# A change to a kernel

A Trainium2 kernel in raw Bass. Each change is traced through the code before it is run; then its result is given, and at the end why.

## The inputs

From the reference program:

~~~python
kernel_name = 'mk_decoder_postln_d1_seqx_r4_99ec3c'
~~~

The reference program's inputs, by name, type and shape:

~~~text
x: float32 [4, 1024, 256]
ctx_768: float32 [4, 64, 192]
mask_BxS2_bf1: bool [4, 64]
L0_attn_norm1_w: float32 [256]
L0_attn_norm2_w: float32 [256]
L0_attn_in_proj_w: float32 [1024, 256]
L0_attn_in_proj_b: float32 [1024]
L0_attn_conv_w: float32 [512, 1, 4]
L0_attn_conv_b: float32 [512]
L0_attn_x_proj_w: float32 [96, 512]
L0_attn_dt_proj_w: float32 [512, 64]
L0_attn_dt_proj_b: float32 [512]
L0_attn_A_log: float32 [512, 16]
L0_attn_D_ssm: float32 [512]
L0_attn_out_proj_w: float32 [256, 512]
L0_attn_out_proj_b: float32 [256]
L0_attn_proj_write_w: float32 [256, 256]
L0_attn_proj_read_w: float32 [256, 256]
L0_attn_decay: float32 []
L0_xattn_Wq: float32 [256, 256]
L0_xattn_Wk: float32 [192, 256]
L0_xattn_Wv: float32 [192, 256]
L0_xattn_Wo: float32 [256, 256]
L0_ffn_Wg: float32 [256, 8]
L0_ffn_bg: float32 [8]
L0_ffn_W1: float32 [8, 256, 1024]
L0_ffn_b1: float32 [8, 1024]
L0_ffn_W2: float32 [8, 1024, 256]
L0_ffn_b2: float32 [8, 256]
L0_ffn_gamma: float32 [256]
L0_ffn_beta: float32 [256]
~~~

## The kernel

This version passes the check below. Parts that the changes do not touch are left out, as marked.

~~~python
from contextlib import ExitStack
import numpy as np
import concourse.bass as bass
from concourse import mybir
ALU = mybir.AluOpType
ACT = mybir.ActivationFunctionType
AX = mybir.AxisListType
F32 = mybir.dt.float32
BF16 = mybir.dt.bfloat16
I32 = mybir.dt.int32
U32 = mybir.dt.uint32
U8 = mybir.dt.uint8
# ... lines 13 to 27 left out
def decoder_layer(nc, x, ctxT, ctx_mask, norm1_w, norm2_w, in_wT, in_b, conv_w, conv_b, xp_wT, dt_wT, dt_b,
# ... lines 29 to 32 left out
    NS = A_log.shape[2]
# ... lines 34 to 41 left out
    KD = D // P
    KI = DI // P
    HALF = T // 2
    JT = HALF // P
# ... lines 46 to 73 left out
    with ExitStack() as ctx:
# ... lines 75 to 79 left out
        psD = ctx.enter_context(nc.psum_tensor("psD", [P, RING, BANK], F32))
        c_dram = nc.dram_tensor("c_dram", (2 * B * 2 * NS, T // 2), F32, kind="Internal").ap()
# ... lines 82 to 89 left out
        xp_w_sb = sb("xp_w_sb", [P, KI, R + 2 * NS])
# ... lines 91 to 101 left out
        alog_sb = sb("alog_sb", [P, KI, NS])
        negA = sb("negA", [P, KI, NS])
# ... lines 104 to 120 left out
        bc = sb("bc", [P, 2, JT, 2 * NS])
        carry = sb("carry", [P, 2, NS, KI])
# ... lines 123 to 148 left out
        xnT = by_half(carve(2 * KD * HALF))
        xm = by_ring(carve(KI * HALF))
        xd = carve(HALF)
# ... lines 152 to 239 left out
        bg_full = sem("bg_full")
        bg_by_act, bg_by_dve = sem("bg_by_act"), sem("bg_by_dve")
# ... lines 242 to 259 left out
        small_found = sem("small_found")
        slope_ready = sem("slope_ready")
        cubic_step = sem("cubic_step")
        series_step = sem("series_step")
        gate_ready = sem("gate_ready")
        replaced = sem("replaced")
        dt_ready = sem("dt_ready")
        dtu_ready = sem("dtu_ready")
        b_by_act = sem("b_by_act")
        b_by_pool = sem("b_by_pool")
        da_ready = sem("da_ready")
        dbu_full = sem("dbu_full")
        scanned = sem("scanned")
        c_stored = sem("c_stored")
        c_loaded = [sem(f"c_loaded{q}") for q in range(4)]
        carried = sem("carried")
        c_weighed = sem("c_weighed")
        summed = sem("summed")
        y_kept = sem("y_kept")
        diag_ready = sem("diag_ready")
        xb_ready = sem("xb_ready")
        sum01 = sem("sum01")
        base_ready = sem("base_ready")
        ln_stats = sem("ln_stats")
        ln_done = sem("ln_done")
        blocks_ready = sem("blocks_ready")
        score_max = sem("score_max")
        expo = sem("expo")
        sum_inv = sem("sum_inv")
        route_step = sem("route_step")
        gap_exp = sem("gap_exp")
        routed = sem("routed")
        steps_ready = sem("steps_ready")
        xs_zeroed = sem("xs_zeroed")
        xs_sorted = sem("xs_sorted")
        xs_loaded = sem("xs_loaded")
        w_ready = [sem("w_ready0"), sem("w_ready1")]
        tileT_full = sem("tileT_full")
        tileT_ready = sem("tileT_ready")
        hid_full = sem("hid_full")
        hid_ready = sem("hid_ready")
        gelu_ready = sem("gelu_ready")
        turn_full = sem("turn_full")
        hidT_ready = sem("hidT_ready")
        y_full = sem("y_full")
        y_ready = sem("y_ready")
        y_stored = sem("y_stored")
        picked_in = [sem(f"picked_in{q}") for q in range(B)]
        x2_stored = sem("x2_stored")
        x2_first = sem("x2_first")
        x2_middle = sem("x2_middle")
        eps_ready = sem("eps_ready")
        expert_ready = sem("expert_ready")
        fin_step = sem("fin_step")
        fin_root = sem("fin_root")
        stored = sem("stored")
        waits_passed = sem("waits_passed")
        CONSTS = 10
        CHUNKS = NS * KI
# ... lines 319 to 325 stand in the diff
        XB, NORM, KEEP_Y = 1, 1, 6
        XNT = [3, 4]
        IN = [6, 9, 12, 15]
# ... lines 329 to 345 stand in the diff
        for g0 in range(GROUPS):
            for slot_at in range(-1, ITEMS + 1):
                for r in range(CHUNKS):
                    for name, times, shift, by, later in STAGES:
                        if r in times and 0 <= slot_at + shift < ITEMS:
                            now = (g0 * (ITEMS + 2) + slot_at) * CHUNKS + r
                            assert not drained_by[by] or drained_by[by][-1] <= now + later
                            assert len(bg_jobs) < 2 or bg_jobs[-2][2] <= now + 1
                            drained_by[by].append(now + later)
                            bg_at[name, g0 * ITEMS + slot_at + shift, times.index(r)] = (len(bg_jobs), len(drained_by[by]))
                            bg_jobs.append((by, len(drained_by[by]), now + later))
        def filled(name, i, j):
            return bg_at[name, i, j][0] + 1
        def taken(name, i, j):
            return bg_at[name, i, j][1]
        def bg_bank(name, i, j):
            return FILL_BANKS + bg_at[name, i, j][0] % 2
        def alone(engine):
            engine.sem_inc(waits_passed, 1)
        def chunk(c):
            q, n, f = c // CHUNKS, c % CHUNKS // KI, c % KI
            return q, n, f
        def item_at(p):
            q = p // 2
            return p % 2, q, q // 2, q % 2
        def when(c):
            s, r = divmod(c, CHUNKS)
            items = [q if 0 <= q < ITEMS else None for q in (s - 1, s, s + 1, s + 2)]
            return (r, *items)
        order_d = [("score", 0, 0), ("score", 0, 1), ("score", 1, 0), ("score", 1, 1)]
        order_a = []
        for t in range(TT + 2):
            order_d += [("score", t + 2, n) for n in range(2) if t + 2 < TT]
            order_d += [("out", t - 1, 0)] if 1 <= t <= TT else []
            order_a += [("probs", t, n) for n in range(2) if t < TT]
            order_a += [("heads", t - 2, 0)] if t >= 2 else []
        assert len(order_d) == len(order_a) == 3 * TT
        def score_job(t, n):
            return order_d.index(("score", t, n))
        def out_job(t):
            return order_d.index(("out", t, 0))
        def probs_job(t, n):
            return order_a.index(("probs", t, n))
        def heads_job(t):
            return order_a.index(("heads", t, 0))
        GAP_STEP = NT + 1
        SEL_STEP = GAP_STEP + NT + 4
        FIN_NORM = 3 * TT + 1
        FIN_PER = TT + TT + 2 * FIN_NORM + 3
        batch_order = [0, B - 1] + list(range(1, B - 1))
        turn_order = [(k, 2 * q + half) for q in batch_order for half in range(2) for k in range(KD)]
        assert CH == 2 * B and x2_out.offset == x2[:, NT - TT:NT, :].offset
        block = ctx.enter_context(nc.Block())
        loads = [
            (in_w_sb[:, :, :], in_wT.rearrange("(k p) f -> p k f", p=P)),
            (out_w_sb[:, :, :], out_wT.rearrange("(k p) f -> p k f", p=P)),
            (xp_w_sb[:, :, :], xp_wT.rearrange("(k p) f -> p k f", p=P)),
            (dt_w_sb[:, :], dt_wT),
            (write_w_sb[:, :, :], write_wT.rearrange("(k p) f -> p k f", p=P)),
# ... lines 405 to 409 left out
            (in_b_sb[:, :], in_b),
            (conv_w_sb[:, :, :], conv_w),
            (conv_b_sb[:, :], conv_b),
            (dt_b_sb[:, :], dt_b),
            (d_sb[:, :], D_ssm),
            (alog_sb[:, :, :], A_log),
            (out_b_sb[:, :], out_b.rearrange("(a n) -> a n", a=1).broadcast_to([P, D])),
            (lng[:, 0:1], decay.rearrange("(a n) -> a n", a=1).broadcast_to([P, 1])),
            (mask_u8[:, :, :], ctx_mask.rearrange("(a b) m -> a b m", a=1)),
            (wk_sb[:, :, :], Wk.rearrange("(c p) f -> p c f", p=CP)),
            (wv_sb[:, :, :], Wv.rearrange("(c p) f -> p c f", p=CP)),
            (wg_sb[:, :, :], Wg.rearrange("(k p) f -> p k f", p=P)),
            (bg_sb[:, :], bg.rearrange("(a n) -> a n", a=1).broadcast_to([P, E])),
            (gamma_sb[:, :], gamma.rearrange("(a n) -> a n", a=1).broadcast_to([P, D])),
            (beta_sb[:, :], beta.rearrange("(a n) -> a n", a=1).broadcast_to([P, D])),
        ] + [(ctx_sb[:, :, b, r * M:(r + 1) * M], ctxT[b].rearrange("(c p) m -> p c m", p=CP))
             for b in range(B) for r in range(2)]
        LOADED = 16 * len(loads)
        ZEROED = 16 * (-(-(TILES + 1) // 4) + (TILES - FEWEST) // 4)
        def load_expert(engine, e, r):
            one = bass.ds(e, 1)
            engine.dma_start(w1_sb[:, r, :, :], W1[one].rearrange("a (k p) f -> p (a k) f", p=P)).then_inc(w_ready[r], 16)
            engine.dma_start(w2_sb[:, r, :, :], W2[one].rearrange("a (k p) f -> p (a k) f", p=P)).then_inc(w_ready[r], 16)
            engine.dma_start(b1_sb[:, r, :], b1[one, :].broadcast_to([P, HID])).then_inc(w_ready[r], 16)
            engine.dma_start(b2_sb[:, r, :], b2[one, :].broadcast_to([P, D])).then_inc(w_ready[r], 16)
        def expert_tiles(engine, e):
            return (engine.value_load(bound[0:1, bass.ds(e, 1)], min_val=0, max_val=TILES - 1),
                    engine.value_load(bound[0:1, bass.ds(e + 1, 1)], min_val=2, max_val=TILES))
        @block.sync
        def _(sp):
            sp.sem_inc(x2_stored, 16)
            for u in range(2):
                sp.dma_start(xin[:, u, :, :], x[u].rearrange("(t p) d -> p t d", p=P)).then_inc(x_loaded[u], 16)
            for dst, src in loads[0::2]:
                sp.dma_start(dst, src).then_inc(w_loaded, 16)
            def keep_x2(b):
                sp.wait_ge(ln_done, b * (2 * TT) + 2 * TT)
                sp.dma_start(x2_dram[bass.ds(b * TT, TT)].rearrange("t p d -> p t d"), x2_out).then_inc(x2_stored, 16)
            sp.wait_ge(consts_ready, 1)
            rows = xs_dram.rearrange("(p r) d -> p (r d)", p=P)
            for c in range(-(-(TILES + 1) // 4)):
                lo, hi = c * 4 * D, min((c + 1) * 4 * D, (TILES + 1) * D)
                sp.dma_start(rows[:, lo:hi], zeros[:, 0:hi - lo]).then_inc(xs_zeroed, 16)
            rows = ys_dram[FEWEST * P:TILES * P, :].rearrange("(p r) d -> p (r d)", p=P)
            for c in range((TILES - FEWEST) // 4):
                sp.dma_start(rows[:, c * 4 * D:(c + 1) * 4 * D], zeros[:, :]).then_inc(xs_zeroed, 16)
            def store_c(i):
                sp.wait_ge(bg_by_act, taken("xd", i, 0))
                sp.dma_start(c_dram[i * NS:(i + 1) * NS, :], xd[R + NS:R + 2 * NS, :]).then_inc(c_stored, 16)
            def keep_o2(i, j):
                u, q, m, h = item_at(i % ITEMS)
                sp.wait_ge(bg_by_dve, taken("mo", i, j))
                sp.dma_start(o2_dram[u, h * JT + j], o2_tile[:, j % 2, :]).then_inc(o2_stored[j % 2], 16)
            for g0 in range(GROUPS):
                i0 = g0 * ITEMS
                store_c(i0)
                for v in range(ITEMS * NS):
                    q, n = divmod(v, NS)
# ... lines 468 to 483 stand in the diff
                    b = g0 * 2 + u
                    if u == 0:
                        for r in range(2):
                            sp.wait_ge(o2_stored[r], 16 * (g0 + 1) * ITEMS)
                    else:
                        sp.wait_ge(act_drained, job_a(b - 1, "oT", 2 * KD) + RING)
                        sp.wait_ge(base_ready, b * 2)
                    sp.dma_start(o2, o2_dram[u].rearrange("t p d -> p t d")).then_inc(o2_again, 16)
                    if u == 1:
                        sp.wait_ge(ln_done, b * 2 * TT)
                    sp.dma_start(base, x[b].rearrange("(t p) d -> p t d", p=P)).then_inc(x_again, 16)
                    if u == 1:
                        keep_x2(b - 1)
                    sp.wait_ge(sum01, b + 1)
                    if b + 2 < B:
                        sp.dma_start(xin[:, u, :, :], x[b + 2].rearrange("(t p) d -> p t d", p=P)).then_inc(x_loaded[u], 16)
                if g0 + 1 < GROUPS:
                    keep_x2(g0 * 2 + 1)
            sp.wait_ge(x2_stored, 16 * B)
            sp.wait_ge(ln_done, B * 2 * TT)
            sp.dma_start(x2[:, 0:TT, :], x2_dram[0:TT].rearrange("t p d -> p t d")).then_inc(x2_first, 16)
            sp.dma_start(x2[:, TT:NT - TT, :], x2_dram[TT:NT - TT].rearrange("t p d -> p t d")).then_inc(x2_middle, 16)
            sp.wait_ge(xs_sorted, 16 * 2 * NT)
            sp.wait_ge(routed, 1)
            sp.dma_start(tile_in, xs_dram[0:P, :]).then_inc(xs_loaded, 16)
            tiles = sp.value_load(bound[0:1, E:E + 1], min_val=FEWEST, max_val=TILES)
            with sp.Fori(0, tiles) as i:
                sp.wait_ge(tileT_full, i + 2)
                sp.wait_ge(xs_loaded, i * 16 + 16)
                alone(sp)
                sp.dma_start(tile_in, xs_dram[bass.ds(i * P + P, P), :]).then_inc(xs_loaded, 16)
            out_v = out.rearrange("b (t p) d -> p (b t) d", p=P)
            for q in range(B):
                sp.wait_ge(fin_step, FIN_PER * (q + 1))
                sp.dma_start(out_v[:, q * TT:(q + 1) * TT, :], acc[:, q * TT:(q + 1) * TT, :]).then_inc(stored, 16)
            sp.wait_ge(stored, 16 * B)
        @block.gpsimd
        def _(pool):
            pool.memset(zeros[:, :], 0.0).then_inc(consts_ready, 1)
            pool.memset(ident[:, :], 0.0).then_inc(consts_step, 1)
            pool.memset(ones[:, :], 1.0).then_inc(consts_ready, 1)
            pool.memset(headmask[:, :], 1.0 / float(HD) ** 0.5).then_inc(consts_step, 1)
            pool.memset(pairmask[:, :], 1.0).then_inc(consts_step, 1)
            pool.memset(below[:, :], 1.0).then_inc(consts_step, 1)
            pool.iota(iota_i, pattern=[[1, T]], base=-1, channel_multiplier=-1).then_inc(consts_ready, 1)
            pool.iota(expert_i[:, :], pattern=[[1, E]], base=0, channel_multiplier=0).then_inc(consts_ready, 1)
            pool.wait_ge(consts_step, 4)
            pool.affine_select(out=below[:, :], in_=below[:, :], compare_op=ALU.is_ge, fill=0.0, base=-1,
                               pattern=[[1, P]], channel_multiplier=-1).then_inc(consts_ready, 1)
            pool.affine_select(out=ident[:, :], in_=ident[:, :], compare_op=ALU.not_equal, fill=1.0, base=0,
                               pattern=[[-1, P]], channel_multiplier=1).then_inc(consts_ready, 1)
            pool.affine_select(out=headmask[:, :], in_=headmask[:, :], compare_op=ALU.is_ge, fill=0.0, base=0,
                               pattern=[[-HD, 8]], channel_multiplier=1).then_inc(consts_step, 1)
            pool.wait_ge(consts_step, 5)
            pool.affine_select(out=headmask[:, :], in_=headmask[:, :], compare_op=ALU.is_ge, fill=0.0, base=HD - 1,
                               pattern=[[HD, 8]], channel_multiplier=-1).then_inc(consts_ready, 1)
            pool.affine_select(out=pairmask[:, 0:1], in_=pairmask[:, 0:1], compare_op=ALU.is_ge, fill=0.0,
                               base=M - 1, pattern=[[0, 1]], channel_multiplier=-1).then_inc(consts_ready, 1)
# ... lines 542 to 546 left out
            for g0 in range(GROUPS):
                i0 = g0 * ITEMS
# ... lines 549 to 553 left out
                def normalise(i):
# ... lines 555 to 557 left out
                    else:
                        pool.wait_ge(bg_full, filled("xnT", i - 1, KD - 1))
                    if i - 3 >= i0:
                        pool.wait_ge(bg_full, filled("mo", i - 3, JT - 1))
# ... lines 562 to 571 left out
                def spread_b(v):
                    q, n = divmod(v, NS)
                    i = i0 + q
                    if n == 0:
                        pool.wait_ge(bg_by_act, taken("uT", i, KI - 1))
                        pool.wait_ge(bg_by_act, taken("bcT", i, 0))
# ... lines 578 to 581 left out
                def weigh_c(c):
                    q, n, f = chunk(c)
                    v = c // KI
                    if f == 0:
                        pool.wait_ge(c_loaded[v % C_SLOTS], 16 * (g0 * ITEMS * NS // C_SLOTS + v // C_SLOTS + 1))
                        u, layer_half, m, h = item_at(q)
                        if h == 0:
# ... lines 589 to 592 left out
                            pool.wait_ge(carried, (g0 * 4 + m * 2 + u) * NS + n + 1)
# ... lines 594 to 597 left out
                for c in range(-2 * CHUNKS, RUN + TAIL):
                    r, k, s, p, p2 = when(c)
                    if (c + 6) % KI == 0 and 0 <= (c + 6) // KI < ITEMS * NS:
# ... lines 601 to 603 left out
                    if s is not None and s < 4 and r == XB:
                        add_bias(i0 + s)
                    if p is not None and r == NORM:
                        normalise(i0 + p)
                    if p is not None and r in CUBIC:
                        soften(i0 + p, CUBIC.index(r))
                for u in range(2):
                    b = g0 * 2 + u
                    pool.wait_ge(x_again, b * 16 + 16)
                    if u == 0:
                        pool.wait_ge(bg_by_dve, taken("mo", i0 + ITEMS - 1, JT - 1))
# ... lines 615 to 655 left out
        def _(act):
# ... lines 657 to 672 left out
            def turned(b, stage, dst, scale=None, shift=0, halves_first=True):
                for j in range(2 * KD):
                    k, half = (j % KD, j // KD) if halves_first else (j // 2, j % 2)
                    kw = {} if scale is None else {"scale": scale[:, k:k + 1]}
# ... lines 677 to 681 left out
            for g0 in range(GROUPS):
                i0 = g0 * ITEMS
# ... lines 684 to 686 left out
                def square(i, j):
# ... lines 688 to 691 left out
                    if m == 1:
                        act.wait_ge(bg_by_dve, taken("mo", i - 4, j))
# ... lines 694 to 745 left out
                def spread_b(v, j):
                    q, n = divmod(v, NS)
# ... lines 748 to 763 left out
                for c in range(-2 * CHUNKS, RUN + TAIL):
# ... lines 765 to 767 left out
                    for j in range(JS):
                        if (c + 6 - j) % KI == 0 and 0 <= (c + 6 - j) // KI < ITEMS * NS:
                            spread_b((c + 6 - j) // KI, j)
                    if k is not None and r == KEEP_Y:
                        keep_y(i0 + k)
                    if p2 is not None and r in SQUARE:
                        square(i0 + p2, SQUARE.index(r))
                    if p is not None and r - 1 in XNT:
                        j = XNT.index(r - 1)
                        if j == 0 and p >= 2:
                            act.wait_ge(bg_full, filled("gate", i0 + p - 2, KI - 1))
                        bg_drain("xnT", i0 + p, j, xnT[:, p % 2, j, :], scale=norm_sb[:, p // 4, j:j + 1])
                    if p is not None and r - 1 in IN:
                        last_tap(i0 + p, IN.index(r - 1))
                    if s is not None and r - 1 in GATE:
                        f = GATE.index(r - 1)
                        if f == 0 and s >= 1:
                            act.wait_ge(bg_by_dve, taken("turn", i0 + s - 1, JT - 1))
                        bg_drain("gate", i0 + s, f, gate[:, f, :], ACT.Identity, bias=in_b_sb[:, KI + f:KI + f + 1])
                    if p is not None and r == SILU:
                        silu_conv(i0 + p)
                    if k is not None and r == SILU:
                        silu_gate(i0 + k)
                    if p is not None and r - 1 in XD:
                        i = i0 + p
                        act.wait_ge(c_stored, 16 * i)
                        bg_drain("xd", i, 0, xd[0:R + 2 * NS, :], rows=R + 2 * NS)
                    if p is not None and r - 1 in BCT:
                        i = i0 + p
                        act.wait_ge(bg_full, filled("bcT", i, 0))
                        act.activation(bc[:, p % 2, :, :], psD[:, bg_bank("bcT", i, 0), 0:JT * 2 * NS]
                                       .rearrange("p (t c) -> p t c", t=JT), ACT.Copy).then_inc(bg_by_act, 1)
                    if p is not None and r - 1 in Z:
                        decline(i0 + p, Z.index(r - 1))
                    if p is not None:
                        for f in range(KI):
                            if r == SLOPE[f]:
                                slope(i0 + p, f)
                    if r == LOGS:
                        if p is not None:
                            logarithms(i0 + p)
                        if p2 is not None:
                            log_rms(i0 + p2)
                    if p2 is not None and r == RMS:
                        find_rms(i0 + p2)
                    if p is not None and r - 1 in UT:
                        i, f = i0 + p, UT.index(r - 1)
# ... lines 815 to 877 left out
        def _(pe):
# ... lines 879 to 882 left out
            def turn(b, stage, src, ready=None, first=0):
                for j in range(2 * KD):
                    k, half = j % KD, j // KD
                    if ready is not None and k == 0:
# ... lines 887 to 914 left out
            for g0 in range(GROUPS):
                i0 = g0 * ITEMS
# ... lines 917 to 921 left out
                def turn_y(i, j):
                    pe.wait_ge(y_kept, i * JT + j + 1)
                    claim_bg("turn", i, j)
                    for f in range(KI):
                        mm = pe.transpose(psD[:, bg_bank("turn", i, j), f * P:(f + 1) * P], yT[:, j, f * P:(f + 1) * P], ident[:, :])
                    mm.then_inc(bg_full, 1)
                def leave(i, j):
                    claim_bg("mo", i, j)
                    pe.wait_ge(bg_by_dve, taken("turn", i, j))
                    product(psD[:, bg_bank("mo", i, j), 0:D], [(y[:, j % 2, f, :], out_w_sb[:, f, :]) for f in range(KI)])\
                        .then_inc(bg_full, 1)
                def turn_xn(i, k):
                    pe.wait_ge(normed, (i + 1) * JT)
                    claim_bg("xnT", i, k)
                    for t in range(JT):
                        mm = pe.transpose(psD[:, bg_bank("xnT", i, k), t * P:(t + 1) * P], xn[:, t, k * P:(k + 1) * P], ident[:, :])
                    mm.then_inc(bg_full, 1)
                def project_in(name, i, f, column):
                    pe.wait_ge(bg_by_act, taken("xnT", i, KD - 1))
                    claim_bg(name, i, f)
                    product(psD[:, bg_bank(name, i, f), :],
                            [(in_w_sb[:, k, column * P:(column + 1) * P], xnT[:, i % 2, k, :]) for k in range(KD)])\
                        .then_inc(bg_full, 1)
                def project_x(i):
                    claim_bg("xd", i, 0)
                    for k in range(KI):
                        pe.wait_ge(xm_ready, i * KI + k + 1)
                        mm = pe.matmul(psD[0:R + 2 * NS, bg_bank("xd", i, 0), :], xp_w_sb[:, k, :], xm[:, k, :],
                                       start=k == 0, stop=k == KI - 1)
                    mm.then_inc(bg_full, 1)
                def turn_bc(i):
                    claim_bg("bcT", i, 0)
                    pe.wait_ge(bg_by_act, taken("xd", i, 0))
                    for t in range(JT):
                        mm = pe.transpose(psD[:, bg_bank("bcT", i, 0), t * 2 * NS:(t + 1) * 2 * NS],
                                          xd[R:R + 2 * NS, t * P:(t + 1) * P], ident[R:R + 2 * NS, R:R + 2 * NS])
                    mm.then_inc(bg_full, 1)
                def project_dt(i, f):
                    claim_bg("z", i, f)
                    pe.matmul(psD[:, bg_bank("z", i, f), :], dt_w_sb[:, f * P:(f + 1) * P], xd[0:R, :],
                              start=True, stop=True).then_inc(bg_full, 1)
                def turn_u(i, f):
                    pe.wait_ge(dtu_ready, i * KI + f + 1)
                    claim_bg("uT", i, f)
                    for t in range(JT):
                        mm = pe.transpose(psD[:, bg_bank("uT", i, f), t * P:(t + 1) * P], dtu[:, f, t * P:(t + 1) * P], ident[:, :])
                    mm.then_inc(bg_full, 1)
                def fill(c):
                    if c % KI == 0:
                        pe.wait_ge(b_by_act, JS * (g0 * ITEMS * NS + c // KI + 1))
                        pe.wait_ge(b_by_pool, g0 * ITEMS * NS + c // KI + 1)
                    if c >= FILL_BANKS:
                        pe.wait_ge(scanned, g0 * RUN + c - FILL_BANKS + 1)
                    for j in range(JT):
                        mm = pe.transpose(psD[:, c % FILL_BANKS, j * P:(j + 1) * P],
                                          g[:, (c // KI) % 2, j, c % KI * P:(c % KI + 1) * P], ident[:, :])
                    mm.then_inc(dbu_full, 1)
                def open_y(i):
                    for j in range(JT):
                        if i > i0:
                            pe.wait_ge(y_kept, (i - 1) * JT + j + 1)
                        for f in range(KI):
                            mm = pe.matmul(psA[:, j, f * P:(f + 1) * P], xm[:, f, j * P:(j + 1) * P], diag_d[:, f, :],
                                           start=f == 0, stop=False, skip_group_check=True)
                        mm.then_inc(opened, 1)
                def add_y(c):
                    q, n, f = chunk(c)
                    if c % CHUNKS == 0:
                        open_y(i0 + q)
                    pe.wait_ge(c_weighed, g0 * RUN + c + 1)
                    for j in range(JT):
                        mm = pe.matmul(psA[:, j, f * P:(f + 1) * P], h_ring[:, c % H_SLOTS, j * P:(j + 1) * P], ident[:, :],
                                       is_transpose=True, start=False, stop=n == NS - 1, skip_group_check=True)
                    mm.then_inc(summed, 1)
                claim_a(job_a(2 * g0, "oT", 0) + RING - 1)
                claim_d(job_d(2 * g0, "mem", 0) + RING - 1)
                if g0 == 0:
                    pe.wait_ge(diag_ready, KI)
                for c in range(-2 * CHUNKS, RUN + TAIL):
                    r, k, s, p, p2 = when(c)
                    if 0 <= c + FILL_AHEAD < RUN:
# ... lines 1003 to 1008 stand in the diff
                        turn_xn(i0 + p, XNT.index(r))
                    if p is not None and r in IN:
                        project_in("in", i0 + p, IN.index(r), IN.index(r))
                    if p is not None and r in XD:
# ... lines 1013 to 1020 stand in the diff
                        turn_u(i0 + p, UT.index(r))
                    if s is not None and r in GATE:
                        project_in("gate", i0 + s, GATE.index(r), KI + GATE.index(r))
                pe.wait_ge(bg_by_dve, taken("mo", i0 + ITEMS - 1, JT - 1))
                for u in range(2):
                    b = g0 * 2 + u
                    pe.wait_ge(o2_again, b * 16 + 16)
                    turn(b, "oT", o2)
                    pe.wait_ge(act_drained, job_a(b, "oT", 2 * KD) + RING)
                    pe.wait_ge(blocks_ready, b * 3 + 1)
                    for j in range(TT // 2):
                        claim_a(job_a(b, "v", j))
                        token_rows(bank_a("v", j), psA, 2 * j, oT[:, :, 1:T + 1], write_w_sb, KD).then_inc(act_full, 1)
                    for j, (i, half) in enumerate(MEM_S):
                        lo, hi = max(P * i, half * HALF), (half + 1) * HALF
                        claim_d(job_d(b, "mem", j))
                        product(psD[:, bank_d("mem", j), 0:hi - lo],
                                [(oT[:, k, P * i:P * i + P], oT[:, k, 1 + lo:1 + hi]) for k in range(KD)]).then_inc(dve_full, 1)
                    pe.wait_ge(act_drained, job_a(b, "v", TT // 2) + RING)
                    pe.wait_ge(dve_drained, job_d(b, "mem", len(MEM_S)) + RING)
                    for j in range(2 * KD):
                        k, half = j // 2, j % 2
                        claim_a(job_a(b, "rT", j))
                        tiles = [i for i in range(TT) if (i, half) in MEM_S]
                        for i in tiles:
                            lo, hi = max(P * i, half * HALF), (half + 1) * HALF
                            at0 = sm_first[(i, half)]
                            mm = pe.matmul(psA[:, bank_a("rT", j), lo - half * HALF:HALF], v_sb[:, i, k * P:(k + 1) * P],
                                           sm_flat[:, at0:at0 + hi - lo], start=i == 0, stop=i == tiles[-1])
                        mm.then_inc(act_full, 1)
                    pe.wait_ge(act_drained, job_a(b, "rT", 2 * KD) + RING)
                    for j in range(TT // 2):
                        claim_d(job_d(b, "rp", j))
                        token_rows(bank_d("rp", j), psD, 2 * j, rT, read_w_sb, KD).then_inc(dve_full, 1)
                    turn(b, "xaT", xa, ln_done, b * (2 * TT))
                    for j in range(2 * KD):
                        f, half = j // 2, j % 2
                        if f == 0:
                            pe.wait_ge(act_drained, job_a(b, "xaT", (half + 1) * KD) + RING)
                        claim_a(job_a(b, "qT", j))
                        product(psA[:, bank_a("qT", j), :], [(wq_sb[:, k, f * P:(f + 1) * P],
                                xaT[:, k, half * HALF:(half + 1) * HALF]) for k in range(KD)]).then_inc(act_full, 1)
                    pe.wait_ge(act_drained, job_a(b, "qT", 2 * KD) + RING)
                    pe.wait_ge(blocks_ready, b * 3 + 3)
                    def scores(t):
                        for n in range(2):
                            j = score_job(t, n)
                            claim_d(job_d(b, "score", j))
                            bank = psD[:, bank_d("score", j), :]
                            pe.matmul(bank, qT[:, n, t * P:(t + 1) * P], kblk[:, n, :, :].rearrange("p h m -> p (h m)"),
                                      start=True, stop=False)
                            pe.matmul(bank.rearrange("p (h m) -> p h m", h=8), mask_ones[:, :], mask_row[0:1, bass.ds(b, 1), :].broadcast_to([1, 8, M]),
                                      start=False, stop=True).then_inc(dve_full, 1)
                    def turn_probs(t):
                        for n in range(2):
                            j = probs_job(t, n)
                            pe.wait_ge(expo, b * (2 * TT) + (2 * t + n + 1))
                            claim_a(job_a(b, "probs", j))
# ... lines 1079 to 1122 left out
            def logits(q):
                j = batch_order.index(q)
# ... lines 1125 to 1198 left out
        def _(dve):
# ... lines 1200 to 1270 left out
            for g0 in range(GROUPS):
                i0 = g0 * ITEMS
# ... lines 1273 to 1275 left out
                def gate_y(i, j):
                    if j == 0:
                        dve.wait_ge(gate_ready, KI * (i + 1))
                    bank = bg_wait("turn", i, j)
                    dve.tensor_tensor(y[:, j % 2, :, :], bank.rearrange("p (k t) -> p k t", k=KI),
                                      gate[:, :, j * P:(j + 1) * P], ALU.mult).then_inc(bg_by_dve, 1)
                def leave(i, j):
                    bank = bg_wait("mo", i, j)
                    u, q, m, h = item_at(i - i0)
                    t = h * JT + j
                    if m == 0:
                        if j == 0:
                            dve.wait_ge(xb_ready, g0 * 4 + (i - i0) + 1)
                        dve.tensor_tensor(xin[:, u, t, :], bank[:, 0:D], xin[:, u, t, :], ALU.add).then_inc(bg_by_dve, 1)
                    else:
                        earlier = g0 * ITEMS + (i - i0 - 4) * 2 + j // 2
                        if earlier:
                            dve.wait_ge(o2_stored[j % 2], 16 * earlier)
                        dve.tensor_tensor(o2_tile[:, j % 2, :], bank[:, 0:D], out_b_sb[:, :], ALU.add).then_inc(bg_by_dve, 1)
# ... lines 1295 to 1298 left out
                    bank = psD[:, bg_bank("in", i, f), :]
                    if cols == 1:
                        dve.wait_ge(bg_full, filled("in", i, f))
                        dve.wait_ge(tap0_ready, i * KI + f + 1)
                    else:
                        dve.wait_ge(conv_step, n + cols - 1)
                    last = dve.scalar_tensor_tensor(xm[:, f, cols:], bank[:, 0:HALF - cols], conv_w_sb[:, f, tap:tap + 1],
                                                    xm[:, f, cols:], op0=ALU.mult, op1=ALU.add)
                    last.then_inc(conv_step, 1)
                    if cols == TAPS - 1:
                        dve.wait_ge(conv_step, n + cols)
                        if h == 0:
                            dve.wait_ge(halo_ready, 5)
                        else:
                            dve.wait_ge(halo_ready, 5 * (g0 * 4 + m * 2 + u + 2))
                        which = 0 if h == 0 else 1 + u
                        dve.tensor_tensor(xm[:, f, 0:cols], xm[:, f, 0:cols], halo_sum[:, which, f, :], ALU.add).then_inc(conv_step, 1)
                        dve.tensor_copy(halo[:, 1 + u, f, :], bank[:, HALF - cols:HALF]).then_inc(bg_by_dve, 1)
                def add_dt_b(i, f):
                    bank = bg_wait("z", i, f)
                    dve.wait_ge(soft_abs, i * KI + f + 1)
                    dve.tensor_scalar(dt[:, i % 2, f, :], bank, dt_b_sb[:, f:f + 1], 0.0, ALU.add, ALU.max).then_inc(bg_by_dve, 1)
                def find_small(i, f):
                    dve.wait_ge(soft_exp, i * KI + f + 1)
                    dve.tensor_scalar(is_small[:, f, :], soft_e[:, f, :], SMALL_E, None, ALU.is_lt)\
                        .then_inc(small_found, 1)
                def expand(i, f):
                    dve.wait_ge(cubic_step, i * KI + f + 1)
                    dve.scalar_tensor_tensor(series[:, f % 2, :], series[:, f % 2, :], 1.0, soft_e[:, f, :],
                                             op0=ALU.add, op1=ALU.mult).then_inc(series_step, 1)
                def replace(i, f):
                    n = i * KI + f
                    dve.wait_ge(series_step, n + 1)
                    dve.wait_ge(small_found, n + 1)
                    dve.wait_ge(soft_log, n + 1)
                    dve.copy_predicated(soft_ln[:, f, :], is_small[:, f, :], series[:, f % 2, :]).then_inc(replaced, 1)
                def finish_dt(i, f):
                    dve.wait_ge(replaced, i * KI + f + 1)
                    dve.tensor_tensor(dt[:, i % 2, f, :], dt[:, i % 2, f, :], soft_ln[:, f, :], ALU.add).then_inc(dt_ready, 1)
                def times_u(i, f):
                    dve.wait_ge(dt_ready, i * KI + f + 1)
                    dve.tensor_tensor(dtu[:, f, :], dt[:, i % 2, f, :], xm[:, f, :], ALU.mult).then_inc(dtu_ready, 1)
                def scan(c):
                    q, n, f = chunk(c)
                    u, layer_half, m, h = item_at(q)
                    if f == 0 and h == 1:
                        dve.wait_ge(carried, (g0 * 4 + m * 2 + u) * NS + n + 1)
                    if c >= H_SLOTS:
                        dve.wait_ge(summed, g0 * RUN + c - H_SLOTS + 1)
                    dve.wait_ge(da_ready, g0 * RUN + c + 1)
                    dve.wait_ge(dbu_full, g0 * RUN + c + 1)
                    dve.tensor_tensor_scan(h_ring[:, c % H_SLOTS, :], da_ring[:, c % DA_SLOTS, :], psD[:, c % FILL_BANKS, :],
                                           0.0 if h == 0 else carry[:, u, n, f:f + 1], ALU.mult, ALU.add)\
                       .then_inc(scanned, 1)
                for c in range(-2 * CHUNKS, RUN + TAIL):
                    r, k, s, p, p2 = when(c)
                    if 0 <= c < RUN:
                        scan(c)
                    if p is not None and r == 0 and item_at(p)[3] == 1:
# ... lines 1358 to 1365 stand in the diff
                                if r == IN[f] + 4 - tap:
                                    convolve(i0 + p, f, tap)
                        if r - 2 in Z:
                            add_dt_b(i0 + p, Z.index(r - 2))
                    if k is not None and r - 1 in TURN:
                        gate_y(i0 + k, TURN.index(r - 1))
                    if p is not None:
                        for f in range(KI):
                            if r == SMALL[f]:
                                find_small(i0 + p, f)
                            if r == SERIES[f]:
                                expand(i0 + p, f)
                            if r == REPLACE[f]:
                                replace(i0 + p, f)
                            if r == FINISH[f]:
                                finish_dt(i0 + p, f)
                            if r == TIMES[f]:
                                times_u(i0 + p, f)
                for u in range(2):
                    b = g0 * 2 + u
                    dve.memset(oT[:, :, 0:1], 0.0).then_inc(blocks_ready, 1)
                    for j, (i, half) in enumerate(MEM_S):
                        lo, hi = max(P * i, half * HALF), (half + 1) * HALF
                        at0 = sm_first[(i, half)]
                        dve.wait_ge(dve_full, job_d(b, "mem", j) + 1)
                        dve.tensor_tensor(sm_flat[:, at0:at0 + hi - lo], psD[:, bank_d("mem", j), 0:hi - lo],
                                          strip[:, lo - P * i:hi - P * i], ALU.mult).then_inc(dve_drained, 1)
                    for k in range(KD):
                        last = dve.tensor_tensor(kblk[:, k, :, :], kT[:, k, bass.ds(b, 1), :].broadcast_to([P, 8, M]),
                                                 headmask[:, :].unsqueeze(2).broadcast_to([P, 8, M]), ALU.mult)
                    last.then_inc(blocks_ready, 1)
                    for r in range(2):
                        dve.tensor_scalar(vblk[:, :, r, 0:HD], vdup[:, bass.ds(b, 1), :].rearrange(
                            "p o (q r d) -> p (o q) r d", r=2, d=HD)[:, :, r, :], pairmask[:, r:r + 1], None, ALU.mult)
                        last = dve.tensor_copy(vblk[:, :, r, HD:VW], pairmask[:, r:r + 1].unsqueeze(1)
                                               .broadcast_to([P, HEADS // 2, 1]))
                    last.then_inc(blocks_ready, 1)
                    dve.wait_ge(base_ready, b * 2 + 2)
                    for j in range(TT // 2):
                        dve.wait_ge(dve_full, job_d(b, "rp", j) + 1)
                        dve.scalar_tensor_tensor(base[:, 2 * j:2 * j + 2, :].rearrange("p t d -> p (t d)"),
                                                 psD[:, bank_d("rp", j), :], ALPHA * SHRINK,
                                                 base[:, 2 * j:2 * j + 2, :].rearrange("p t d -> p (t d)"),
                                                 op0=ALU.mult, op1=ALU.add).then_inc(dve_drained, 1)
                        if j >= 1:
                            tile_stats(b, "rp", j - 1, base)
                    tile_stats(b, "rp", TT // 2 - 1, base)
                    layer_norm(b, 0, base, xa)
                    def less_max(t):
                        for n in range(2):
                            j = score_job(t, n)
                            bank = psD[:, bank_d("score", j), :].rearrange("p (h m) -> p h m", h=8)
                            dve.wait_ge(dve_full, job_d(b, "score", j) + 1)
                            dve.tensor_reduce(mx[:, n, :], bank, AX.X, ALU.max).then_inc(score_max, 1)
                            dve.wait_ge(score_max, b * (2 * TT) + (2 * t + n + 1))
                            if t >= 4:
                                dve.wait_ge(act_full, job_a(b, "probs", probs_job(t - 4, n)) + 1)
                            dve.tensor_tensor(prob[:, t % 4, n, :].rearrange("p (h m) -> p h m", h=8), bank,
                                              mx[:, n, :].unsqueeze(2).broadcast_to([P, 8, M]), ALU.subtract)\
# ... lines 1425 to 1609 left out
~~~

## The check

Each version is built for the chip and then run in the instruction-level simulator with its race detector on. The run must end, and the outputs must be finite and agree with the reference within bounds. A version can fail by a data race, a semaphore race, a deadlock, NaN or inf, wrong values, a read of memory that it has not written, or a refusal by the build. The simulator fills memory that was never written with NaN and refuses most reads of bytes that still belong to an earlier tile.

## Change 1, to the kernel above

~~~diff
--- before.py
+++ after.py
@@ -319,7 +319,7 @@
         ITEMS = 8
         GROUPS = B // 2
         RUN = ITEMS * CHUNKS
-        TAIL = 60
+        TAIL = 64
         DA_SLOTS, H_SLOTS, C_SLOTS = 6, 8, 4
         FILL_BANKS = 2
         FILL_AHEAD, SUM_AFTER, DECAY_AHEAD, WEIGH_AFTER = 2, 6, 4, 4
@@ -329,17 +329,17 @@
         SQUARE = [8, 11, 14, 17]
         SILU = 21
         XD, BCT = [23], [25]
-        TURN, MO = [24, 25, 27, 29], [26, 27, 29, 31]
-        Z = [29, 31, 33, 35]
-        SLOPE, LOGS, RMS = [33, 35, 43, 44], 38, 40
-        SMALL = [34, 36, 40, 46]
-        CUBIC = [35, 37, 45, 46]
-        SERIES = [38, 39, 47, 49]
-        REPLACE, FINISH, TIMES = [41, 42, 48, 50], [43, 44, 51, 52], [45, 46, 53, 54]
-        GATE = [38, 40, 42, 44]
-        UT = [47, 48, 55, 56]
-        STAGES = (("mo", MO, -1, "dve", 1), ("xnT", XNT, 1, "act", 1), ("in", IN, 1, "dve", 4),
-                  ("xd", XD, 1, "act", 1), ("bcT", BCT, 1, "act", 1), ("turn", TURN, -1, "dve", 1), ("z", Z, 1, "dve", 2),
+        Z = [27, 29, 31, 33]
+        SLOPE, LOGS, RMS = [31, 33, 41, 42], 36, 38
+        SMALL = [30, 32, 34, 36]
+        CUBIC = [33, 35, 43, 44]
+        SERIES = [37, 38, 45, 46]
+        REPLACE, FINISH, TIMES = [39, 40, 48, 49], [41, 42, 51, 52], [43, 44, 54, 55]
+        UT = [45, 46, 55, 56]
+        TURN, MO = [46, 49, 52, 55], [49, 52, 54, 57]
+        GATE = [56, 58, 60, 62]
+        STAGES = (("turn", TURN, -1, "dve", 1), ("mo", MO, -1, "dve", 2), ("xnT", XNT, 1, "act", 1), ("in", IN, 1, "dve", 4),
+                  ("xd", XD, 1, "act", 1), ("bcT", BCT, 1, "act", 1), ("z", Z, 1, "dve", 2),
                   ("uT", UT, 1, "act", 1), ("gate", GATE, 0, "act", 1))
         bg_at, drained_by = {}, {"act": [], "dve": []}
         bg_jobs = []
@@ -468,16 +468,18 @@
                     i = i0 + q
                     if n == 8 and q + 1 < ITEMS:
                         store_c(i + 1)
-                    if q - 1 >= 4:
-                        for j in range(JT):
-                            if n == 8 + max(j, 1):
-                                keep_o2(i - 1, j)
+                    if n == NS - 1 and q - 1 >= 4:
+                        keep_o2(i - 1, 0)
+                    if n < JT - 1 and q - 2 >= 4:
+                        keep_o2(i - 2, n + 1)
                     if n == 0:
                         sp.wait_ge(c_stored, 16 * (i + 1))
                     if v >= C_SLOTS:
                         sp.wait_ge(c_weighed, g0 * RUN + (v - C_SLOTS + 1) * KI)
                     sp.dma_start(c_rows[:, v % C_SLOTS, :], c_dram[i * NS + n:i * NS + n + 1, :].broadcast_to([P, HALF]))\
                       .then_inc(c_loaded[v % C_SLOTS], 16)
+                for j in range(1, JT):
+                    keep_o2(i0 + ITEMS - 2, j)
                 for j in range(JT):
                     keep_o2(i0 + ITEMS - 1, j)
                 for u in range(2):
@@ -1003,6 +1005,8 @@
                         fill(c + FILL_AHEAD)
                     if 0 <= c - SUM_AFTER < RUN:
                         add_y(c - SUM_AFTER)
+                    if k is not None and r in TURN:
+                        turn_y(i0 + k, TURN.index(r))
                     if k is not None and r in MO:
                         leave(i0 + k, MO.index(r))
                     if p is not None and r in XNT:
@@ -1013,8 +1017,6 @@
                         project_x(i0 + p)
                     if p is not None and r in BCT:
                         turn_bc(i0 + p)
-                    if k is not None and r in TURN:
-                        turn_y(i0 + k, TURN.index(r))
                     if p is not None and r in Z:
                         project_dt(i0 + p, Z.index(r))
                     if p is not None and r in UT:
@@ -1358,8 +1360,8 @@
                         u, q, m, h = item_at(p)
                         dve.wait_ge(bg_by_dve, taken("in", i0 + p - 2, KI - 1))
                         sum_halo(halo[:, 1 + u, :, :], halo_sum[:, 1 + u, :, :], 5 * (g0 * 4 + m * 2 + u + 1) + 4)
-                    if k is not None and r - 1 in MO:
-                        leave(i0 + k, MO.index(r - 1))
+                    if k is not None and r - 2 in MO:
+                        leave(i0 + k, MO.index(r - 2))
                     if p is not None:
                         for f in range(KI):
                             for tap in range(TAPS - 1):
~~~

### Trace

1. The diff, hunk by hunk.
- Hunk 1: `TAIL` 60 to 64, the end of `range(-2 * CHUNKS, RUN + TAIL)` on PE, ACT, DVE and Pool.
- Hunk 2: `Z`, `SLOPE`, `LOGS`, `RMS`, `SMALL`, `CUBIC`, `SERIES`, `REPLACE`, `FINISH`, `TIMES`, `UT` retimed. `TURN`, `MO`, `GATE` move late. In `STAGES` "turn" goes first and the "mo" drain moves to +2. This touches `bg_at`, the two bg banks, `bg_full`, `bg_by_act`, `bg_by_dve`.
- Hunk 3 (SP): `keep_o2` calls move, which touches `o2_tile`, `o2_stored[0/1]`, `c_loaded`.
- Hunks 4 and 5 (PE): `turn_y` moves ahead of `leave`.
- Hunk 6 (DVE): `leave` at `r - 2 in MO`.

2. Sizes. `IN` has 4 entries (KI = 4), `TURN` has 4 (JT = 4, HALF = 512). With r up to 56 in the old `UT` and `n == 8 + max(j, 1)`, NS = 16 and CHUNKS = 64 fit. RUN = 512. Item i is p in slot i-1, s in slot i, k in slot i+1. The tail slot is 8, r = 0..63. The latest k job is DVE `leave` at 57+2 = 59. ACT drains the last gate at r = 63, inside the slot.

3. Builder asserts. bg jobs in fill order, as fill→drain: xnT 3→4, 4→5; in 6→10, 9→13, 12→16, 15→19; xd 23→24; bcT 25→26; z 27→29, 29→31, 31→33, 33→35; uT 45→46; turn0 46→47; uT1 46→47; turn1 49→50; mo0 49→51; turn2 52→53; mo1 52→54; mo2 54→56; turn3 55→56; uT2 55→56; uT3 56→57; gate0 56→57; mo3 57→59; gate 58→59, 60→61, 62→63.
The rule is that the job two back drains by now+1. Tight cases: turn0 needs 35≤47; uT1 46≤47; mo0 47≤50; mo1 51≤53; mo2 53≤55; turn3 54≤56; uT2 56≤56; uT3 56≤57; gate0 56≤57; mo3 57≤58; gate1 57≤59; gate2 59≤61. All hold.
DVE drain times 47, 50, 51, 53, 54, 56, 56, 59 and ACT times 46, 47, 56, 57, 57, 59 are monotone. Both asserts are met.

4. Do ties drain in the counted order? DVE at r = 56: the count gives mo2 before turn3, and the loop has `leave` (54+2) before `gate_y` (55+1), which matches. PE order per r is turn, mo, xnT, in, xd, bcT, z, uT, gate, as in `STAGES`. ACT at r = 57: the count gives uT3 first, then gate0 (both filled at r = 56, "uT" precedes "gate"). The ACT loop prints `if s is not None and r - 1 in GATE` far ahead of `if p is not None and r - 1 in UT`. So at r = 57 ACT drains gate0 first and uT3 second. The old lists (`GATE` 38..44, `UT` 47..56) had no such tie. The counts `taken("uT", i, 3)` and `taken("gate", i-1, 0)` are now swapped against the real increments of `bg_by_act`.

5. Which slots have both jobs? s and p are both present in slots 0..6. Take slot 0, with N increments of `bg_by_act` before r = 57. The table says uT3 of item 1 is N+1 and gate0 of item 0 is N+2. In fact gate0 makes N+1 and uT3 makes N+2.

6. Does the swap close a wait cycle? PE at r = 56: uT3 claims the bank two jobs back (turn3, absent in slot 0, so uT1; otherwise DVE r = 56). gate0 claims behind uT2, drained by ACT at r = 56. ACT at 57 waits for `filled("gate", s, 0)`, which PE reaches without any ACT work of r = 57. Then uT3 is already filled. No cycle forms here. The bodies of `claim_bg` and `bg_drain` are left out; they are taken by their names and by `bg_jobs`.

7. Who waits on the swapped count? In slots 1..6 the next job is mo3 at r = 57. Its bank is `FILL_BANKS + len(bg_jobs) % 2`, the same bank as uT3, two jobs back. `claim_bg("mo", i, 3)` waits for `bg_by_act` ≥ N+1. The gate0 drain meets that, while the uT3 drain has not yet read its bank. The only other wait in `leave` is `pe.wait_ge(bg_by_dve, taken("turn", i, j))`, met by DVE at r = 56, which does not depend on ACT r = 57. In slot 0 no k exists, so the next job is gate1 at r = 58, in uT3's bank. Its claim again needs only N+1. `project_in` otherwise waits on `taken("xnT", i, KD - 1)`, long past.
Between them PE runs `fill(c + 2)` and `add_y(c - 6)`. `fill(59)`, `fill(60)` wait for scans 57 and 58 (`scanned` ≥ 58, 59), and `fill(60)` waits on `b_by_act`. Those scans need `da_ready` for chunks 57 and 58, produced `DECAY_AHEAD` = 4 steps earlier, around r = 53/54 on ACT. `spread_b(15, j)` is at c = 54+j at the head of ACT's step, ahead of that step's drains. If JS ≤ 4 it falls at or before r = 57, before the uT drain. None of these puts the uT3 read before the PE write. For mo3 at r = 57 only `fill(59)` and `add_y(51)` intervene, which is weaker still.
So a matmul writes the PSUM bank with nothing ordering it after ACT's read of uT3. The Trainium skill, "PSUM — Partial Sum Buffer", states that two engines on one bank and quadrant collide and that the hardware does not arbitrate.

8. Second user of the count: Pool `spread_b` at `n == 0` waits `taken("uT", i, KI - 1)` = N+1. The gate0 drain meets it, so Pool may read the last uT block before ACT has written it. It runs at c+6 = 64, r = 58. That is a read-after-write in SBUF without order; the read itself is in lines left out.

9. SP order. `keep_o2(i-1, 0)` at n = 15 waits for DVE `leave` at r = 51 of slot q. SP's earlier wait for v = 16q+15 comes after it. DVE up to r = 51 needs `summed` for chunk ≤ 43 of the slot, hence c rows to n = 10, already issued. `keep_o2(i-2, n+1)` at n = 0..2 of slot q needs mo1..3 of slot q-1, r = 54, 56, 59. SP reaches v = 16q after `c_weighed` covers row n = 11 of item q-1, and rows to n = 15 are issued.
Is there a cycle through `o2_stored`? `leave(i, 2)` waits for `earlier` = (i-4)*2+1 on `o2_stored[0]`, the store j = 0, issued at n = 15, before row 15. It needs only r = 51. `leave(i, 3)` at r = 59 waits for the store j = 1, issued at v = 16(q+1), before its c load. SP gets there once row 14's wait, and row 15's wait on `c_weighed` ≥ chunk 47, pass. It then waits for r = 54 only, so no cycle. Stores: item 4 at q = 5, 6; item 5 at q = 6, 7; item 6 j = 0 at q = 7, the rest in the new loop; item 7 in the old loop. Each semaphore gets 8 per group, matching `16 * (g0 + 1) * ITEMS`.

10. DVE chain. `find_small(f)` at 30, 32, 34, 36 waits on `soft_exp` from `decline` at 28, 30, 32, 34. `expand` at 37, 38, 45, 46 follows `CUBIC` at 33, 35, 43, 44. `replace` at 39 follows `LOGS` = 36. `times_u(3)` at 55 precedes uT3 at 56, and `times_u(2)` at 54 precedes uT2 at 55. ACT's gate0 wait on `taken("turn", s-1, 3)` is DVE r = 56, whose fill needs only DVE r = 54. `silu_gate` at r = 21 of the next slot follows the drains at 57..63 and precedes `gate_y` at 47. These close.

11. Ranking. The build asserts hold and no deadlock was found. The tie at ACT r = 57 makes PE's bank claim and Pool's uT wait pass one increment early. This is structural, from slot 0 of the first group on. The expected first report is an unordered access: PE's write to the uT3 bank against ACT's read, or Pool's read of uT. A read of unwritten memory by Pool in slot 0 or a semaphore report is the lesser possibility. A data race is forecast.

Verdict before the run: it fails with a data race (chance of passing: 6 in 100).

### Result

The version failed with a data race.

~~~text
PsumBankConflict: PSUM bank conflict (core 0): PE WRITE(psD) and the earlier Activation READ(psD) both use PSUM bank 7, partitions 0-31, and nothing orders them: the earlier instruction is Activation instruction #214 and engine PE is only synchronized with Activation instructions through #213.
Prior Instruction I-5441 : ACT Activation wait:S[bg_full]>=32 out=[dt.float32@arena_set+24960:[[41552, 128], [512, 4], [1, 128]]] in=[dt.float32@psD_set+1536:[[2048, 128], [1, 512]], 0, 1, 0] func=ActivationFunctionType.Copy  update:S[bg_by_act]++1
Current Instruction I-11838 :  PE Matmult wait:S[bg_by_act]>=16 out=[dt.float32@psD_set+1536:[[2048, 128], [1, 512]]] in=[dt.float32@arena_set+8192:[[41552, 128], [1, 512]], dt.float32@in_w_sb_set+640:[[2048, 128], [1, 128]]] start_tensor_calc=True stop_tensor_calc=False tile_size=(128, 128) tile_position=(0, 0) 
~~~

## Trying a fix

Steps 4 and 7 found it. PE's `bg_by_act` >= 16 is slot 0's gate1 claim (`in_w_sb` offset 640 is column 5). The table calls uT3 the 16th drain; gate0's drain supplies it. The Activation `bg_full` >= 32 is uT3. The fill order must put gate before uT.

~~~diff
--- before.py
+++ after.py
@@ -341,5 +341,5 @@
         STAGES = (("turn", TURN, -1, "dve", 1), ("mo", MO, -1, "dve", 2), ("xnT", XNT, 1, "act", 1), ("in", IN, 1, "dve", 4),
                   ("xd", XD, 1, "act", 1), ("bcT", BCT, 1, "act", 1), ("z", Z, 1, "dve", 2),
-                  ("uT", UT, 1, "act", 1), ("gate", GATE, 0, "act", 1))
+                  ("gate", GATE, 0, "act", 1), ("uT", UT, 1, "act", 1))
         bg_at, drained_by = {}, {"act": [], "dve": []}
         bg_jobs = []
@@ -1020,8 +1020,8 @@
                     if p is not None and r in Z:
                         project_dt(i0 + p, Z.index(r))
+                    if s is not None and r in GATE:
+                        project_in("gate", i0 + s, GATE.index(r), KI + GATE.index(r))
                     if p is not None and r in UT:
                         turn_u(i0 + p, UT.index(r))
-                    if s is not None and r in GATE:
-                        project_in("gate", i0 + s, GATE.index(r), KI + GATE.index(r))
                 pe.wait_ge(bg_by_dve, taken("mo", i0 + ITEMS - 1, JT - 1))
                 for u in range(2):
~~~

Table and PE now place gate0 before uT3 at r = 56, as ACT drains them at r = 57, so gate1 and Pool wait for the right drain. The bank asserts still hold: gate0 needs turn3 (56), uT3 needs uT2 (56), mo3 needs gate0 (57). PE's wait for DVE step 56 closes no cycle. The main risk is a second fault in left-out lines, such as arena reuse by the later `turn_y` reads. Chance of passing: 80 in 100.

The patched version passed the check.

The pass confirms that agreeing the fill order with ACT's drain order removes the conflict; the patched version was not run on a chip. It cures the fault and keeps all the change's times; at r = 56, uT3 now fills behind gate0. The cause's "must put gate before uT" is too strong: draining uT before gate in the ACT loop should also do, though that was not run. Neither hunk was tested alone.

## Why change 1 failed

`bg_by_act` counts drains, so ACT has to drain in the order that the `STAGES` loop numbers them. This rule comes from the code; the assert's `<=` admits a tie without checking that order. Before the change, gate drained at 39 to 45 and uT at 48 to 57, so these two did not tie.

The Trainium skill, "PSUM — Partial Sum Buffer", says that overlapping engines on one bank and quadrant raise `PSUM_COLLISION` and that colliding readers mostly get wrong data, so a chip is exposed.

The trace in hindsight. Step 4 decided it by finding the tie at ACT r = 57, and step 7 named the slot 0 pair that the check then reported.

One phrase in step 10 is false: "whose fill needs only DVE r = 54". At r = 55 PE first runs `fill(57)`, which waits for the scan of chunk 55, at DVE r = 55. No cycle follows.

Steps 6 and 7 rested on the left-out `claim_bg` and `bg_drain`; the message's wait bears out that reading of the claim. The guesses on `JS` and `da_ready` stay unchecked, but the reported conflict supports their conclusion for slot 0. Step 8's Pool read is in left-out lines and went unreported; the patched version makes the count that it waits on exact.

To carry over. When retiming stages whose waits come from a table of counts on one shared semaphore, list the steps of each engine that increments it. For every tie, compare the table's order with the order of the `if` blocks in that engine's loop, since an assert with `<=` admits ties.
